# A change to a kernel

A Trainium2 kernel in Tile for eight cores. Each change is traced through the code before it is run; then its result is given, and at the end why.

## The inputs

From the reference program:

~~~python
kernel_name = 'mk_seq_preln_d1_jaxref_r8_197ccc'
~~~

The reference program's inputs, by name, type and shape, before any split over the cores:

~~~text
L0_attn_x: bfloat16 [4, 1024, 128]
L0_attn_Wq: bfloat16 [128, 512]
L0_attn_Wkv: bfloat16 [128, 1024]
L0_attn_Wout: bfloat16 [512, 128]
L0_attn_lambda_q1: bfloat16 [32]
L0_attn_lambda_k1: bfloat16 [32]
L0_attn_lambda_q2: bfloat16 [32]
L0_attn_lambda_k2: bfloat16 [32]
L0_attn_gamma: bfloat16 [64]
L0_ffn_sim_matrix: bfloat16 [128, 16]
L0_ffn_gates: bfloat16 [16]
L0_ffn_q_proj: bfloat16 [16, 128, 64]
L0_ffn_k_proj: bfloat16 [16, 128, 64]
L0_ffn_v_proj: bfloat16 [16, 128, 64]
L0_ffn_o_proj: bfloat16 [16, 64, 128]
~~~

## The kernel

This version passes the check below.

~~~python
import math
from collections import deque
from contextlib import ExitStack
import numpy as np
import concourse.bass as bass
import concourse.tile as tile
from concourse import mybir
from concourse.libnrt import (
    PhysicalAddress,
    get_dma_mask_from_physical,
    logical_to_physical_core_id,
)
F32 = mybir.dt.float32
BF = mybir.dt.bfloat16
AF = mybir.ActivationFunctionType
OP = mybir.AluOpType
LAMBDA_INIT = 0.8 - 0.6 * math.exp(-0.3 * 1)
NPASS = 4
NEG = -1e30
BIG = 1e30
def input_shard_spec():
    return {}
def _phys(arm, rank):
    first = arm.logical - arm.logical % 8
    return logical_to_physical_core_id(first + rank, arm.node_id_4, trn_type="TRN2")
def kernel(tc, ins, outs):
    nc = tc.nc
    out = outs[0]
    x = ins["L0_attn_x"]
    with ExitStack() as es:
        const = es.enter_context(tc.sbuf_pool(name="const", bufs=1))
        work = es.enter_context(tc.sbuf_pool(name="work", bufs=2))
        fwork = es.enter_context(tc.sbuf_pool(name="fwork", bufs=3))
        ppool = es.enter_context(tc.sbuf_pool(name="ppool", bufs=4))
        psS = es.enter_context(tc.psum_pool(name="psS", bufs=3))
        psA = es.enter_context(tc.psum_pool(name="psA", bufs=1))
        psM = es.enter_context(tc.psum_pool(name="psM", bufs=1))
        def sbank(shape, dt, name):
            return psS.tile(shape, dt, name=name, tag="S")
        def mbank(shape, dt, name):
            return psM.tile(shape, dt, name=name, tag="m")
        pid = nc.sync.partition_id()
        bidx = pid // 2
        par = pid % 2
        x5 = x.rearrange("b (i p two) c -> b two p i c", i=4, two=2, p=128)
        xq = const.tile([128, 4, 128], BF, name="xq")
        xo = const.tile([128, 4, 128], BF, name="xo")
        src = x5[bass.ds(bidx, 1), bass.ds(par, 1)].rearrange("b t p i c -> (b t p) i c")
        nc.sync.dma_start(out=xq[:], in_=src)
        src = x5[bass.ds(bidx, 1), bass.ds(1 - par, 1)].rearrange("b t p i c -> (b t p) i c")
        nc.sync.dma_start(out=xo[:], in_=src)
        wq = const.tile([128, 512], BF, name="wq")
        wkv = const.tile([128, 1024], BF, name="wkv")
        nc.scalar.dma_start(out=wq[:], in_=ins["L0_attn_Wq"][:, :])
        nc.scalar.dma_start(out=wkv[:], in_=ins["L0_attn_Wkv"][:, :])
        ptab = nc.inline_tensor(
            np.stack([np.full((128,), NEG, np.float32), np.zeros((128,), np.float32)]),
            name="ptab",
        )
        pb32 = const.tile([128, 128], F32, name="pb32")
        nc.sync.dma_start(
            out=pb32[:], in_=ptab[bass.ds(par, 1), :].rearrange("a c -> (a c)").partition_broadcast(128)
        )
        lamv = const.tile([128, 4, 32], BF, name="lamv")
        for i, n in enumerate(["q1", "k1", "q2", "k2"]):
            nc.sync.dma_start(
                out=lamv[:, i, :], in_=ins["L0_attn_lambda_" + n][:].partition_broadcast(128)
            )
        gcol = const.tile([128, 1], BF, name="gcol")
        for i in range(2):
            nc.sync.dma_start(
                out=gcol[64 * i : 64 * i + 64, :], in_=ins["L0_attn_gamma"][:].unsqueeze(1)
            )
        wout = const.tile([128, 4, 128], BF, name="wout")
        nc.sync.dma_start(
            out=wout[:], in_=ins["L0_attn_Wout"].rearrange("(a p) c -> p a c", p=128)
        )
        simt = const.tile([128, 16], BF, name="simt")
        nc.sync.dma_start(out=simt[:], in_=ins["L0_ffn_sim_matrix"][:, :])
        gat = const.tile([128, 16], BF, name="gat")
        nc.sync.dma_start(out=gat[:], in_=ins["L0_ffn_gates"][:].partition_broadcast(128))
        wqk2 = const.tile([128, 16, 2, 64], BF, name="wqk2")
        wv2 = const.tile([128, 16, 64], BF, name="wv2")
        wo2 = const.tile([128, 8, 128], BF, name="wo2")
        nc.sync.dma_start(out=wqk2[:, :, 0, :], in_=ins["L0_ffn_q_proj"].rearrange("e c d -> c e d"))
        nc.sync.dma_start(out=wqk2[:, :, 1, :], in_=ins["L0_ffn_k_proj"].rearrange("e c d -> c e d"))
        nc.sync.dma_start(out=wv2[:], in_=ins["L0_ffn_v_proj"].rearrange("e c d -> c e d"))
        nc.sync.dma_start(
            out=wo2[:],
            in_=ins["L0_ffn_o_proj"].rearrange("e d c -> (e d) c").rearrange("(j p) c -> p j c", p=128),
        )
        ident = const.tile([128, 128], BF, name="ident")
        phalf = const.tile([128, 16], F32, name="phalf")
        nhalf = const.tile([128, 16], F32, name="nhalf")
        pexp = const.tile([128, 2], F32, name="pexp")
        warm = const.tile([128, 1], F32, name="warm")
        ones = const.tile([128, 128], BF, name="ones")
        hmask = const.tile([128, 2], F32, name="hmask")
        V = const.tile([128, 8, 8, 65], BF, name="V")
        gath = [const.tile([128, 8, 128], BF, name=f"gath{p}") for p in range(NPASS)]
        kv = [const.tile([128, 256], BF, name=f"kv{p}") for p in range(NPASS)]
        kvr = [const.tile([128, 256], BF, name=f"kvr{p}") for p in range(NPASS)]
        trib = const.tile([128, 128], BF, name="trib")
        sel = const.tile([16, 16, 128], BF, name="sel")
        sel2 = const.tile([16, 8, 2, 64], BF, name="sel2")
        def early_consts():
            nc.vector.memset(ident[:], 0.0)
            nc.vector.memset(phalf[:], 0.5)
            nc.vector.memset(nhalf[:], -0.5)
            nc.vector.memset(pexp[:, 0:1], 0.5)
            nc.vector.memset(pexp[:, 1:2], -0.5)
            nc.vector.memset(ones[:], 1.0)
            for g in range(4):
                nc.vector.memset(hmask[32 * g : 32 * g + 32, g % 2 : g % 2 + 1], 1.0)
                nc.vector.memset(hmask[32 * g : 32 * g + 32, 1 - g % 2 : 2 - g % 2], 0.0)
            nc.gpsimd.affine_select(
                out=ident[:], in_=ident[:], compare_op=OP.not_equal, fill=1.0, base=0,
                pattern=[[-1, 128]], channel_multiplier=1,
            )
            nc.scalar.activation(warm[:], phalf[:, 0:1], AF.Exp)
            nc.gpsimd.memset(V[:, :, :, 64:65], 1.0)
        def late_consts():
            nc.gpsimd.memset(trib[:], 0.0)
            nc.gpsimd.affine_select(
                out=trib[:], in_=trib[:], compare_op=OP.is_ge, fill=NEG, base=0,
                pattern=[[1, 128]], channel_multiplier=-1,
            )
            nc.gpsimd.memset(sel[:], 0.0)
            nc.gpsimd.affine_select(
                out=sel[:], in_=sel[:], compare_op=OP.not_equal, fill=1.0, base=0,
                pattern=[[-1, 16], [0, 128]], channel_multiplier=1,
            )
            nc.gpsimd.memset(sel2[:], 0.0)
            nc.gpsimd.affine_select(
                out=sel2[:], in_=sel2[:], compare_op=OP.not_equal, fill=1.0, base=0,
                pattern=[[-2, 8], [-1, 2], [0, 64]], channel_multiplier=1,
            )
            for p in range(NPASS):
                nc.gpsimd.memset(kv[p][64:128, 128:256], 0.0)
        rwd = [nc.dram_tensor(f"rwd{p}", [16, 128], BF) for p in range(NPASS - 1)]
        hT = const.tile([128, 8, 128], BF, name="hT")
        tp8 = psA.tile([128, 8, 128], BF, name="tp8", tag="acc")
        def ln_stats(xt, st, mv, rstd, i0):
            for i in range(i0, i0 + 2):
                nc.vector.bn_stats(out=st[:, i, :], in_=xt[:, i, :])
            for i in range(i0, i0 + 2):
                nc.vector.bn_aggr(out=mv[:, i, :], in_=st[:, i, :])
            nc.vector.tensor_scalar(
                rstd[:, i0 : i0 + 2], mv[:, i0 : i0 + 2, 1], 1e-5, None, op0=OP.add
            )
            nc.gpsimd.tensor_tensor(
                rstd[:, i0 : i0 + 2], rstd[:, i0 : i0 + 2], nhalf[:, 0:2], OP.pow
            )
        def ln_tiles(half):
            return [
                const.tile([128, 4, 6], F32, name=f"st{half}"),
                const.tile([128, 4, 2], F32, name=f"mv{half}"),
                const.tile([128, 4], F32, name=f"rstd{half}"),
            ]
        def ln_apply(xt, half, mv, rstd, h, i):
            nc.vector.tensor_scalar(
                h[:, i, :], xt[:, i, :], mv[:, i, 0:1], rstd[:, i : i + 1],
                op0=OP.subtract, op1=OP.mult,
            )
            nc.tensor.transpose(tp8[:, 4 * half + i, :], h[:, i, :], ident[:])
        def ht_evac(b0, n, eng):
            eng(hT[:, b0 : b0 + n, :], tp8[:, b0 : b0 + n, :])
        QT = [const.tile([128, 2, 4, 128], BF, name=f"QT{p}") for p in range(NPASS)]
        KT = [const.tile([128, 8, 128], BF, name=f"KT{c}") for c in range(4)]
        def proj_q(ps, p, c0):
            for c in range(c0, c0 + 2):
                nc.tensor.matmul(
                    ps[:, c - c0, :], wq[:, c * 128 : c * 128 + 128], hT[:, p, :],
                    start=True, stop=True, skip_group_check=True,
                )
        def proj_kx(ps, c, b0, n):
            nc.tensor.matmul(
                ps, wkv[:, c * 128 : c * 128 + 128],
                hT[:, b0 : b0 + n, :].rearrange("c b t -> c (b t)"), start=True, stop=True,
                skip_group_check=True,
            )
        def evac_kx(ps, c, b0, n):
            nc.vector.tensor_copy(KT[c][:, b0 : b0 + n, :].rearrange("p a t -> p (a t)"), ps)
        def proj_vx(ps, c, b0, n):
            for kk in range(n):
                nc.tensor.matmul(
                    ps[:, kk * 128 : kk * 128 + 128], hT[:, b0 + kk, :],
                    wkv[:, 512 + c * 128 : 512 + c * 128 + 128],
                    start=True, stop=True, skip_group_check=True,
                )
        def evac_vx(ps, c, b0, n):
            nc.vector.tensor_copy(
                V[:, b0 : b0 + n, 2 * c : 2 * c + 2, 0:64],
                ps.rearrange("p (k h d) -> p k h d", k=n, h=2),
            )
        accS = [const.tile([128, 8, 2, 65], F32, name=f"accS{i}") for i in range(2)]
        Ss = {}
        Ps = {}
        accs = [None]
        def qk(n, j):
            p, c = UNITS[n // 2]
            g = n % 2
            S = sbank([128, 2, 512], F32, "S")
            Ss[n, j] = S
            for kk in range(4):
                for b in range(2):
                    rows = slice(64 * b, 64 * b + 64)
                    nc.tensor.matmul(
                        S[:, b, kk * 128 : kk * 128 + 128], KT[c][rows, 4 * g + kk, :],
                        QT[p][rows, j, c, :], start=True, stop=True, skip_group_check=True,
                    )
        def ex(n, j):
            P = ppool.tile([128, 2, 4, 128], BF, name="P")
            Ps[n, j] = P
            S = Ss.pop((n, j))
            nc.scalar.activation(
                P[:].rearrange("p b m q -> p b (m q)"), S[:], AF.Exp, scale=32.0 ** -0.5
            )
        def pvmm(n, j):
            p, c = UNITS[n // 2]
            g = n % 2
            P = Ps.pop((n, j))
            if g == 0 and j == 0:
                t = psA.tile([128, 512], F32, name="acc", tag="acc")
                accs[0] = t[:, 0:260].rearrange("p (b j d) -> p b j d", b=2, j=2)
            for b in range(2):
                for kk in range(4):
                    nc.tensor.matmul(
                        accs[0][:, b, j, :], P[:, b, kk, :], V[:, 4 * g + kk, 2 * c + b, :],
                        start=(g == 0 and j == 0 and b == 0 and kk == 0),
                        stop=(g == 1 and kk == 3), skip_group_check=True,
                    )
        early_consts()
        for p in range(NPASS):
            nc.vector.memset(gath[p][:], 0.0)
        groups = [list(range(8))]
        cc = es.enter_context(
            tc.collective(
                replica_groups=groups,
                shared_outs=[t[:] for t in gath] + [t[:] for t in kvr],
                sems=2 * NPASS,
            )
        )
        def arms():
            return tc.SwitchCoreId([mybir.EngineType.Pool], n=256)
        def send(dst_ap, src_ap, arm, rank, sem):
            ph = _phys(arm, rank)
            pa = PhysicalAddress.from_phys(ph)
            mask = get_dma_mask_from_physical(arm.pa.phys, ph)
            cc.remote_dma(
                dst_ap, src_ap, remote_sem=sem, pid=pa.pnc, routing_id=arm.pa.rid,
                dma_engine_mask=mask,
            )
        def n_engines(arm, src_rank, dst_rank):
            return bin(get_dma_mask_from_physical(_phys(arm, src_rank), _phys(arm, dst_rank))).count("1")
        nlam = const.tile([128, 1], F32, name="nlam")
        woutg = const.tile([128, 4, 128], BF, name="woutg")
        simn = const.tile([128, 16], BF, name="simn")
        sig = const.tile([128, 16], F32, name="sig")
        parb = const.tile([128, 128], BF, name="parb")
        def derived():
            lprod = const.tile([128, 2, 32], F32, name="lprod")
            nc.vector.tensor_tensor(lprod[:, 0, :], lamv[:, 0, :], lamv[:, 1, :], OP.mult)
            nc.vector.tensor_tensor(lprod[:, 1, :], lamv[:, 2, :], lamv[:, 3, :], OP.mult)
            lsum = const.tile([128, 2], F32, name="lsum")
            nc.vector.tensor_reduce(lsum[:], lprod[:], mybir.AxisListType.X, OP.add)
            lexp = const.tile([128, 2], F32, name="lexp")
            yield -2
            nc.scalar.activation(lexp[:], lsum[:], AF.Exp)
            yield -3
            nc.vector.tensor_tensor(nlam[:], lexp[:, 1:2], lexp[:, 0:1], OP.subtract)
            nc.vector.tensor_scalar(nlam[:], nlam[:], -LAMBDA_INIT, None, op0=OP.add)
            gsc = const.tile([128, 1], F32, name="gsc")
            nc.vector.tensor_scalar(gsc[:], gcol[:], 1.0 - LAMBDA_INIT, None, op0=OP.mult)
            nc.vector.tensor_scalar(woutg[:], wout[:], gsc[:], None, op0=OP.mult)
            sgx = const.tile([128, 16], F32, name="sgx")
            nc.vector.tensor_scalar(sgx[:], gat[:], -1.0, 80.0, op0=OP.mult, op1=OP.min)
            yield -2
            nc.scalar.activation(sgx[:], sgx[:], AF.Exp)
            sqf = const.tile([128, 16], F32, name="sqf")
            nc.vector.tensor_tensor(sqf[:], simt[:], simt[:], OP.mult)
            sq = const.tile([128, 16], BF, name="sq")
            nc.vector.tensor_copy(sq[:], sqf[:])
            yield 2
            cps = mbank([128, 16], F32, "cps")
            nc.tensor.matmul(cps[:], ones[:], sq[:], start=True, stop=True)
            cn = const.tile([128, 16], F32, name="cn")
            nc.vector.tensor_scalar(cn[:], cps[:], 1e-24, None, op0=OP.max)
            nc.gpsimd.tensor_tensor(cn[:], cn[:], nhalf[:], OP.pow)
            nc.vector.tensor_scalar(sgx[:], sgx[:], 1.0, None, op0=OP.add)
            nc.vector.reciprocal(sig[:], sgx[:])
            yield -5
            nc.vector.tensor_tensor(simn[:], simt[:], cn[:], OP.mult)
            pd = const.tile([128, 128], F32, name="pd")
            nc.vector.tensor_tensor(pd[:], ident[:], pb32[:], OP.mult)
            nc.vector.tensor_tensor(parb[:], trib[:], pd[:], OP.add)
            yield 1
        def projq_gen(p):
            ps = mbank([128, 4, 128], F32, "pq")
            proj_q(ps[:, 0:2, :], p, 0)
            proj_q(ps[:, 2:4, :], p, 2)
            for j in range(2):
                nc.vector.tensor_scalar(
                    QT[p][:, j, :, :], ps[:], hmask[:, j : j + 1], None, op0=OP.mult
                )
            yield 2
        attn_n = [const.tile([128, 8, 64], BF, name=f"attn_n{i}") for i in range(2)]
        def norm(p, h0, G, tail):
            A = accS[p % 2]
            eng = nc.vector if tail else nc.gpsimd
            O1 = A[:, h0 : h0 + G, 0, 0:64]
            O2 = A[:, h0 : h0 + G, 1, 0:64]
            r = work.tile([128, G, 2], F32, name=f"r{G}")
            nc.vector.reciprocal(r[:], A[:, h0 : h0 + G, :, 64])
            nc.vector.tensor_scalar(r[:, :, 1], r[:, :, 1], nlam[:], None, op0=OP.mult)
            att = work.tile([128, G, 64], F32, name=f"att{G}")
            t2 = work.tile([128, G, 64], F32, name=f"t2{G}")
            eng.tensor_tensor(att[:], O1, r[:, :, 0:1].to_broadcast([128, G, 64]), OP.mult)
            eng.tensor_tensor(t2[:], O2, r[:, :, 1:2].to_broadcast([128, G, 64]), OP.mult)
            eng.tensor_tensor(att[:], att[:], t2[:], OP.add)
            eng.tensor_tensor(t2[:], att[:], att[:], OP.mult)
            yield -(4 if G == 4 else 3)
            ms = work.tile([128, G], F32, name=f"ms{G}")
            nc.vector.tensor_reduce(ms[:], t2[:], mybir.AxisListType.X, OP.add)
            nc.gpsimd.tensor_tensor(ms[:], ms[:], phalf[:, 0:G], OP.pow)
            yield -2
            nc.vector.tensor_scalar(ms[:], ms[:], 0.125, 1e-8, op0=OP.mult, op1=OP.add)
            nc.vector.reciprocal(ms[:], ms[:])
            nc.vector.tensor_tensor(
                attn_n[p % 2][:, h0 : h0 + G, :], att[:],
                ms[:].unsqueeze(2).to_broadcast([128, G, 64]), OP.mult,
            )
            yield 1
        x1s = {}
        def ffn(p, tail):
            def bank(shape, dt, name):
                return sbank(shape, dt, name) if tail else mbank(shape, dt, name)
            an = attn_n[p % 2][:].rearrange("p h d -> p (h d)")
            x1 = fwork.tile([128, 128], F32, name="x1")
            tp = bank([128, 4, 128], BF, "atp")
            for ch in range(4):
                nc.tensor.transpose(tp[:, ch, :], an[:, ch * 128 : ch * 128 + 128], ident[:])
            aT = fwork.tile([128, 4, 128], BF, name="aT")
            nc.vector.tensor_copy(aT[:], tp[:])
            yield 1
            op = bank([128, 128], F32, "op")
            for ch in range(4):
                nc.tensor.matmul(op[:], aT[:, ch, :], woutg[:, ch, :], start=(ch == 0), stop=(ch == 3))
            nc.vector.tensor_tensor(x1[:], op[:], xq[:, p, :], OP.add)
            st = fwork.tile([128, 6], F32, name="st2")
            nc.vector.bn_stats(out=st[:], in_=x1[:])
            mv = fwork.tile([128, 2], F32, name="mv2")
            nc.vector.bn_aggr(out=mv[:], in_=st[:])
            rs = fwork.tile([128, 2], F32, name="rs")
            nc.vector.tensor_scalar(rs[:, 0:1], mv[:, 1:2], 1e-5, None, op0=OP.add)
            nc.vector.reciprocal(rs[:, 0:1], rs[:, 0:1])
            nc.vector.scalar_tensor_tensor(
                rs[:, 1:2], mv[:, 1:2], 128.0, rs[:, 0:1], op0=OP.mult, op1=OP.mult
            )
            nc.vector.tensor_scalar(rs[:, 1:2], rs[:, 1:2], 1e-24, None, op0=OP.max)
            nc.gpsimd.tensor_tensor(rs[:], rs[:], pexp[:], OP.pow)
            yield -2
            h2 = fwork.tile([128, 128], BF, name="h2")
            nc.vector.tensor_scalar(
                h2[:], x1[:], mv[:, 0:1], rs[:, 0:1], op0=OP.subtract, op1=OP.mult
            )
            yield 1
            tp = bank([128, 128], BF, "h2t")
            nc.tensor.transpose(tp[:], h2[:], ident[:])
            h2T = fwork.tile([128, 128], BF, name="h2T")
            nc.vector.tensor_copy(h2T[:], tp[:])
            yield 1
            lg = bank([128, 16], F32, "lg")
            nc.tensor.matmul(lg[:], h2T[:], simn[:], start=True, stop=True)
            L = fwork.tile([128, 24], F32, name="L")
            nc.vector.memset(L[:, 16:24], NEG)
            nc.vector.scalar_tensor_tensor(
                L[:, 0:16], lg[:], rs[:, 1:2], sig[:], op0=OP.mult, op1=OP.subtract
            )
            mx = fwork.tile([128, 8], F32, name="mx")
            nc.vector.max(out=mx[:], in_=L[:, 0:16])
            ia = fwork.tile([128, 2], F32, name="ia")
            nc.vector.tensor_scalar(ia[:, 0:1], mx[:, 0:1], 0.0, None, op0=OP.is_le)
            nc.vector.tensor_scalar(ia[:, 1:2], mx[:, 0:1], 0.0, None, op0=OP.max)
            w = fwork.tile([128, 16], F32, name="w")
            nc.vector.tensor_scalar(
                w[:], L[:, 0:16], 0.0, ia[:, 1:2], op0=OP.max, op1=OP.subtract
            )
            tk = fwork.tile([128, 8], F32, name="tk")
            nc.vector.memset(tk[:, 2:8], NEG)
            nc.vector.tensor_copy(tk[:, 0:2], mx[:, 0:2])
            rp = fwork.tile([128, 24], F32, name="rp")
            nc.vector.match_replace(
                out=rp[:], in_to_replace=tk[:], in_values=L[:], imm_value=BIG
            )
            mk = fwork.tile([128, 16], F32, name="mk")
            nc.vector.tensor_scalar(
                mk[:], rp[:, 0:16], BIG, ia[:, 0:1], op0=OP.is_equal, op1=OP.mult
            )
            nc.vector.scalar_tensor_tensor(
                mk[:], L[:, 0:16], 0.0, mk[:], op0=OP.is_gt, op1=OP.max
            )
            yield -2
            nc.scalar.activation(w[:], w[:], AF.Exp)
            yield -2
            ws = fwork.tile([128, 1], F32, name="ws")
            nc.vector.scalar_tensor_tensor(
                w[:], w[:], 1.0, mk[:], op0=OP.mult, op1=OP.mult, accum_out=ws[:]
            )
            nc.vector.reciprocal(ws[:], ws[:])
            rw = fwork.tile([128, 16], BF, name="rw")
            nc.vector.tensor_scalar(rw[:], w[:], ws[:], None, op0=OP.mult)
            yield 1
            tr = bank([16, 128], BF, "tr")
            nc.tensor.transpose(tr[:], rw[:], ident[:])
            rwT = fwork.tile([16, 128], BF, name="rwT")
            nc.vector.tensor_copy(rwT[:], tr[:])
            yield 1
            hsT = fwork.tile([128, 16, 128], BF, name="hsT")
            rwb2 = fwork.tile([128, 8, 128], BF, name="rwb2")
            if tail:
                for e0 in range(0, 16, 4):
                    ps = bank([128, 4, 128], F32, "rwb")
                    for e in range(4):
                        nc.tensor.matmul(ps[:, e, :], sel[:, e0 + e, :], rwT[:], start=True, stop=True)
                    nc.vector.tensor_tensor(
                        hsT[:, e0 : e0 + 4, :], ps[:],
                        h2T[:].unsqueeze(1).to_broadcast([128, 4, 128]), OP.mult,
                    )
                for e0 in range(0, 8, 4):
                    ps = bank([128, 4, 128], F32, "rwb")
                    for e in range(4):
                        nc.tensor.matmul(
                            ps[:, e, :], sel2[:, e0 + e, :, :].rearrange("p a d -> p (a d)"), rwT[:],
                            start=True, stop=True,
                        )
                    nc.scalar.copy(rwb2[:, e0 : e0 + 4, :], ps[:])
            else:
                nc.sync.dma_start(out=rwd[p][:, :], in_=rwT[:])
                rwb = fwork.tile([128, 16, 128], BF, name="rwbS")
                nc.sync.dma_start(
                    out=rwb[:].rearrange("p e t -> p (e t)"),
                    in_=rwd[p][:, :].rearrange("e t -> (e t)").partition_broadcast(128),
                )
                rv = rwd[p][:, :].rearrange("(j two) t -> two j t", two=2)
                for k in range(2):
                    nc.sync.dma_start(
                        out=rwb2[64 * k : 64 * k + 64, :, :], in_=rv[k].partition_broadcast(64)
                    )
                yield -7
                for e0 in range(0, 16, 8):
                    nc.vector.tensor_tensor(
                        hsT[:, e0 : e0 + 8, :], rwb[:, e0 : e0 + 8, :],
                        h2T[:].unsqueeze(1).to_broadcast([128, 8, 128]), OP.mult,
                    )
                    yield (-1 if e0 == 0 else 1)
            kq = bank([128, 192], F32, "kq")
            for e in range(16):
                nc.tensor.matmul(
                    kq[:, 0:128], wqk2[:, e, :, :].rearrange("p a d -> p (a d)"), hsT[:, e, :],
                    start=(e == 0), stop=(e == 15), skip_group_check=True,
                )
            if not tail:
                yield 1
            for e in range(16):
                nc.tensor.matmul(
                    kq[:, 128:192], hsT[:, e, :], wv2[:, e, :],
                    start=(e == 0), stop=(e == 15), skip_group_check=True,
                )
            q2T = fwork.tile([128, 128], BF, name="q2T")
            nc.vector.tensor_copy(kv[p][0:64, 128:256], kq[64:128, 0:128])
            nc.vector.tensor_copy(
                kv[p][:, 0:128].rearrange("p (a d) -> p a d", a=2),
                kq[:, 128:192].unsqueeze(1).to_broadcast([128, 2, 64]),
            )
            nc.vector.tensor_copy(q2T[:], kq[:, 0:128])
            for arm in arms():
                me = arm.logical % 8
                send(kvr[p][:], kv[p][:], arm, me ^ 1, cc.sems[p])
            yield -3
            for arm in arms():
                me = arm.logical % 8
                cc.wait_inc(cc.sems[p], n_engines(arm, me ^ 1, me), acquire=[kvr[p][:]])
            yield 1
            blocks = [(kv, p)] + [(s_, j) for j in range(p) for s_ in (kv, kvr)] + [(kvr, p)]
            nb_ = len(blocks)
            P2 = fwork.tile([128, 8, 128], BF, name="P2")
            S2t = {}
            CH = 4
            chunks = [blocks[i : i + CH] for i in range(0, nb_ - 1, CH)]
            if len(chunks[-1]) and chunks[-1][-1] == (kvr, p):
                chunks[-1] = chunks[-1][:-1]
            chunks.append([(kvr, p)])
            bi = 0
            for ch in chunks:
                if not ch:
                    continue
                S2 = bank([128, CH * 128], F32, "S2")
                for k, (s_, j) in enumerate(ch):
                    diag = j == p
                    nc.tensor.matmul(
                        S2[:, k * 128 : k * 128 + 128], s_[j][:, 128:256], q2T[:],
                        start=True, stop=True, skip_group_check=True,
                    )
                    if diag:
                        nc.tensor.matmul(
                            S2[:, k * 128 : k * 128 + 128], ident[:],
                            (trib if s_ is kv else parb)[:], start=False, stop=True,
                            skip_group_check=True,
                        )
                nc.scalar.activation(
                    P2[:, bi : bi + len(ch), :].rearrange("p a q -> p (a q)"),
                    S2[:, 0 : len(ch) * 128], AF.Exp, scale=0.125,
                )
                bi += len(ch)
                yield 1
            pv = bank([128, 130], F32, "pv")
            for bi, (s_, j) in enumerate(blocks):
                nc.tensor.matmul(
                    pv[:, 0:128], s_[j][:, 0:128], P2[:, bi, :],
                    start=(bi == 0), stop=(bi == nb_ - 1), skip_group_check=True,
                )
                nc.tensor.matmul(
                    pv[:, 128:129], P2[:, bi, :], ones[:, 0:1],
                    start=False, stop=(bi == nb_ - 1), skip_group_check=True,
                )
            rl = fwork.tile([128, 1], F32, name="rl")
            pvb = fwork.tile([128, 128], BF, name="pvb")
            nc.vector.tensor_copy(pvb[:], pv[:, 0:128])
            nc.vector.reciprocal(rl[:], pv[:, 128:129])
            mxT = fwork.tile([128, 8, 128], BF, name="mxT")
            for e0 in range(0, 8, 4):
                nc.vector.tensor_tensor(
                    mxT[:, e0 : e0 + 4, :], rwb2[:, e0 : e0 + 4, :],
                    pvb[:].unsqueeze(1).to_broadcast([128, 4, 128]), OP.mult,
                )
            yield 1
            o2 = bank([128, 128], F32, "o2")
            for j in range(8):
                nc.tensor.matmul(
                    o2[:], mxT[:, j, :], wo2[:, j, :], start=(j == 0), stop=(j == 7)
                )
            ob = gath[p][:, 0, :]
            nc.vector.scalar_tensor_tensor(ob, o2[:], rl[:], x1[:], op0=OP.mult, op1=OP.add)
            for arm in arms():
                me = arm.logical % 8
                if me != 0:
                    send(gath[p][:, me, :], ob, arm, 0, cc.sems[NPASS + p])
                else:
                    cc.wait_inc(
                        cc.sems[NPASS + p], sum(n_engines(arm, s, 0) for s in range(1, 8)),
                        acquire=[gath[p][:]],
                    )
            ov = out.rearrange("b (i p two) c -> i p b (two c)", i=4, two=2, p=128)
            nc.sync.dma_start(
                out=ov[p], in_=gath[p][:].rearrange("p (b two) c -> p b (two c)", two=2)
            )
            yield 1
        bg = []
        def hook():
            used = False
            for g in list(bg):
                g[0] -= 1
                if g[0] <= 0 and not (used and g[2]):
                    try:
                        used = used or g[2]
                        lag = next(g[1])
                        g[0] = abs(lag)
                        g[2] = lag > 0
                    except StopIteration:
                        bg.remove(g)
        def add(g, psum=True, front=False):
            e = [0, g, psum]
            bg.insert(0, e) if front else bg.append(e)
            return e
        def kv_gens():
            yield from projq_gen(1)
            for c in range(1, 4):
                for g in range(2):
                    ps = mbank([128, 512], F32, "pk")
                    proj_kx(ps[:], c, 4 * g, 4)
                    evac_kx(ps[:], c, 4 * g, 4)
                    yield 1
                    ps = mbank([128, 512], F32, "pvv")
                    proj_vx(ps[:], c, 4 * g, 4)
                    evac_vx(ps[:], c, 4 * g, 4)
                    yield 1
        UNITS = [(0, 0), (1, 0), (0, 1), (1, 1), (0, 2), (0, 3), (1, 2), (1, 3)]
        UNITS += [(2, c) for c in range(4)] + [(3, c) for c in range(4)]
        E = mybir.EngineType
        LAST = {1: (0, 4), 2: (4, 2), 3: (6, 2)}
        with tc.manual_schedule(engines={E.PE, E.Activation, E.DVE, E.Pool}):
            st0, mv0, rstd0 = ln_tiles(0)
            st1, mv1, rstd1 = ln_tiles(1)
            h0 = const.tile([128, 4, 128], BF, name="h0")
            h1 = const.tile([128, 4, 128], BF, name="h1")
            ln_stats(xq, st0, mv0, rstd0, 0)
            ln_stats(xq, st0, mv0, rstd0, 2)
            ln_apply(xq, 0, mv0, rstd0, h0, 0)
            ln_apply(xq, 0, mv0, rstd0, h0, 1)
            ht_evac(0, 2, nc.scalar.copy)
            ln_stats(xo, st1, mv1, rstd1, 0)
            ln_apply(xq, 0, mv0, rstd0, h0, 2)
            ln_apply(xq, 0, mv0, rstd0, h0, 3)
            ht_evac(2, 2, nc.scalar.copy)
            qps = sbank([128, 2, 512], F32, "qps")
            kps = sbank([128, 2, 512], F32, "kps")
            proj_q(qps[:, 0, 0:256].rearrange("p (c t) -> p c t", c=2), 0, 0)
            proj_q(qps[:, 0, 256:512].rearrange("p (c t) -> p c t", c=2), 0, 2)
            proj_kx(kps[:, 0, 0:256], 0, 0, 2)
            proj_kx(kps[:, 0, 256:512], 0, 2, 2)
            proj_vx(qps[:, 1, :], 0, 0, 4)
            def qevac(j, c0, n):
                nc.scalar.activation(
                    QT[0][:, j, c0 : c0 + n, :].rearrange("p c t -> p (c t)"),
                    qps[:, 0, c0 * 128 : (c0 + n) * 128], AF.Identity, scale=hmask[:, j : j + 1],
                )
            qevac(0, 0, 1)
            qevac(1, 0, 1)
            evac_kx(kps[:, 0, :], 0, 0, 4)
            qk(0, 0)
            ln_stats(xo, st1, mv1, rstd1, 2)
            qevac(0, 1, 3)
            qevac(1, 1, 3)
            ln_apply(xo, 1, mv1, rstd1, h1, 0)
            ln_apply(xo, 1, mv1, rstd1, h1, 1)
            ht_evac(4, 2, nc.vector.tensor_copy)
            ln_apply(xo, 1, mv1, rstd1, h1, 2)
            ln_apply(xo, 1, mv1, rstd1, h1, 3)
            ht_evac(6, 2, nc.vector.tensor_copy)
            ex(0, 0)
            proj_kx(kps[:, 1, 0:256], 0, 4, 2)
            proj_kx(kps[:, 1, 256:512], 0, 6, 2)
            evac_kx(kps[:, 1, :], 0, 4, 4)
            qk(0, 1)
            evac_vx(qps[:, 1, :], 0, 0, 4)
            vps = mbank([128, 512], F32, "vps")[:]
            proj_vx(vps, 0, 4, 4)
            evac_vx(vps, 0, 4, 4)
            late_consts()
            add(kv_gens())
            add(derived(), False)
            NR = 8 * NPASS
            norms = {p: [] for p in range(NPASS)}
            def chain(p, c, others):
                yield from norm(p, *LAST[c], False)
                while any(o in bg for o in others):
                    yield -1
                yield from ffn(p, False)
            def evac_acc(n):
                p, c = UNITS[n // 2]
                if n % 2 == 0:
                    return
                nc.vector.tensor_copy(accS[p % 2][:, 2 * c : 2 * c + 2, :, :], accs[0])
                if p == NPASS - 1:
                    if c in LAST:
                        for _ in norm(p, *LAST[c], True):
                            pass
                elif c == 3:
                    add(chain(p, c, norms[p]), False)
                elif c in LAST:
                    norms[p].append(add(norm(p, *LAST[c], False), False, True))
            for n in range(NR):
                p, c = UNITS[n // 2]
                g = n % 2
                if n > 0:
                    ex(n, 0)
                ex(n, 1)
                if n + 1 < NR:
                    qk(n + 1, 0)
                    qk(n + 1, 1)
                if c == 0 and g == 0 and p in (2 - 1, 2):
                    add(projq_gen(p + 1), True, True)
                if g == 1:
                    hook()
                    pvmm(n - 1, 1)
                    pvmm(n, 0)
                    hook()
                else:
                    if n > 0:
                        pvmm(n - 1, 1)
                        evac_acc(n - 1)
                    hook()
                    pvmm(n, 0)
                    hook()
            pvmm(NR - 1, 1)
            evac_acc(NR - 1)
        bg.append([0, ffn(NPASS - 1, True), True])
        while bg:
            for g in list(bg):
                try:
                    next(g[1])
                except StopIteration:
                    bg.remove(g)
~~~

## The check

Each version is built for the chip and then run in the instruction-level simulator with its race detector on. The run must end, and the outputs must be finite and agree with the reference within bounds. A version can fail by a data race, a semaphore race, a deadlock, NaN or inf, wrong values, a read of memory that it has not written, or a refusal by the build. The simulator fills memory that was never written with NaN and refuses most reads of bytes that still belong to an earlier tile. Tile gives a tile its slot at its first write; tiles of one tag take their slots in the order in which the code first writes them, while other ready work may be reordered; a deadlock over slots is found when the kernel is built. The race detector takes semaphore waits and drains, with what follows from them, as order. Queue order serves between TensorE's matmuls and transposes, except in the row-tile case below; on another engine it does not order a compute instruction's write after an earlier compute instruction's read, whatever the distance. It also counts as data races, when nothing orders them, two engines on one PSUM bank and 32-partition quadrant, reads included; two matmuls from different row tiles of one tiling mode into one bank and quadrant; and two Pool instructions in which different Q7 cores both read or both write the same 16 partitions, the cores being counted from each operand's start partition. A wait on an engine's compute instruction covers its earlier compute instructions. Most reads of SBUF or PSUM bytes last written under another tensor's name are refused, padding included.

## Change 1, to the kernel above

~~~diff
--- before.py
+++ after.py
@@ -90,10 +90,10 @@
             in_=ins["L0_ffn_o_proj"].rearrange("e d c -> (e d) c").rearrange("(j p) c -> p j c", p=128),
         )
         ident = const.tile([128, 128], BF, name="ident")
-        phalf = const.tile([128, 16], F32, name="phalf")
-        nhalf = const.tile([128, 16], F32, name="nhalf")
-        pexp = const.tile([128, 2], F32, name="pexp")
-        warm = const.tile([128, 1], F32, name="warm")
+        epsc = const.tile([128, 2], F32, name="epsc")
+        def act_pow(out, in_, expo, bias=0.0, scale=1.0):
+            nc.scalar.activation(out, in_, AF.Ln, bias=bias, scale=scale)
+            nc.scalar.activation(out, out, AF.Exp, scale=expo)
         ones = const.tile([128, 128], BF, name="ones")
         hmask = const.tile([128, 2], F32, name="hmask")
         V = const.tile([128, 8, 8, 65], BF, name="V")
@@ -105,10 +105,6 @@
         sel2 = const.tile([16, 8, 2, 64], BF, name="sel2")
         def early_consts():
             nc.vector.memset(ident[:], 0.0)
-            nc.vector.memset(phalf[:], 0.5)
-            nc.vector.memset(nhalf[:], -0.5)
-            nc.vector.memset(pexp[:, 0:1], 0.5)
-            nc.vector.memset(pexp[:, 1:2], -0.5)
             nc.vector.memset(ones[:], 1.0)
             for g in range(4):
                 nc.vector.memset(hmask[32 * g : 32 * g + 32, g % 2 : g % 2 + 1], 1.0)
@@ -117,7 +113,9 @@
                 out=ident[:], in_=ident[:], compare_op=OP.not_equal, fill=1.0, base=0,
                 pattern=[[-1, 128]], channel_multiplier=1,
             )
-            nc.scalar.activation(warm[:], phalf[:, 0:1], AF.Exp)
+            nc.scalar.preload_act_table_set("natural_log_exp_and_others")
+            nc.vector.memset(epsc[:, 0:1], 1e-5)
+            nc.vector.memset(epsc[:, 1:2], 1e-30)
             nc.gpsimd.memset(V[:, :, :, 64:65], 1.0)
         def late_consts():
             nc.gpsimd.memset(trib[:], 0.0)
@@ -145,12 +143,7 @@
                 nc.vector.bn_stats(out=st[:, i, :], in_=xt[:, i, :])
             for i in range(i0, i0 + 2):
                 nc.vector.bn_aggr(out=mv[:, i, :], in_=st[:, i, :])
-            nc.vector.tensor_scalar(
-                rstd[:, i0 : i0 + 2], mv[:, i0 : i0 + 2, 1], 1e-5, None, op0=OP.add
-            )
-            nc.gpsimd.tensor_tensor(
-                rstd[:, i0 : i0 + 2], rstd[:, i0 : i0 + 2], nhalf[:, 0:2], OP.pow
-            )
+            act_pow(rstd[:, i0 : i0 + 2], mv[:, i0 : i0 + 2, 1], -0.5, bias=epsc[:, 0:1])
         def ln_tiles(half):
             return [
                 const.tile([128, 4, 6], F32, name=f"st{half}"),
@@ -286,10 +279,11 @@
             nc.tensor.matmul(cps[:], ones[:], sq[:], start=True, stop=True)
             cn = const.tile([128, 16], F32, name="cn")
             nc.vector.tensor_scalar(cn[:], cps[:], 1e-24, None, op0=OP.max)
-            nc.gpsimd.tensor_tensor(cn[:], cn[:], nhalf[:], OP.pow)
             nc.vector.tensor_scalar(sgx[:], sgx[:], 1.0, None, op0=OP.add)
             nc.vector.reciprocal(sig[:], sgx[:])
-            yield -5
+            yield -2
+            act_pow(cn[:], cn[:], -0.5)
+            yield -3
             nc.vector.tensor_tensor(simn[:], simt[:], cn[:], OP.mult)
             pd = const.tile([128, 128], F32, name="pd")
             nc.vector.tensor_tensor(pd[:], ident[:], pb32[:], OP.mult)
@@ -319,12 +313,13 @@
             eng.tensor_tensor(t2[:], O2, r[:, :, 1:2].to_broadcast([128, G, 64]), OP.mult)
             eng.tensor_tensor(att[:], att[:], t2[:], OP.add)
             eng.tensor_tensor(t2[:], att[:], att[:], OP.mult)
-            yield -(4 if G == 4 else 3)
+            yield -5
             ms = work.tile([128, G], F32, name=f"ms{G}")
             nc.vector.tensor_reduce(ms[:], t2[:], mybir.AxisListType.X, OP.add)
-            nc.gpsimd.tensor_tensor(ms[:], ms[:], phalf[:, 0:G], OP.pow)
             yield -2
-            nc.vector.tensor_scalar(ms[:], ms[:], 0.125, 1e-8, op0=OP.mult, op1=OP.add)
+            act_pow(ms[:], ms[:], 0.5, bias=epsc[:, 1:2], scale=1.0 / 64.0)
+            yield -2
+            nc.vector.tensor_scalar(ms[:], ms[:], 1e-8, None, op0=OP.add)
             nc.vector.reciprocal(ms[:], ms[:])
             nc.vector.tensor_tensor(
                 attn_n[p % 2][:, h0 : h0 + G, :], att[:],
@@ -332,6 +327,17 @@
             )
             yield 1
         x1s = {}
+        done, sent, stored, kvdone = [], [], [], []
+        ov = out.rearrange("b (i p two) c -> i p b (two c)", i=4, two=2, p=128)
+        def recv(arm, q):
+            cc.wait_inc(
+                cc.sems[NPASS + q], sum(n_engines(arm, r, 0) for r in range(1, 8)),
+                acquire=[gath[q][:]],
+            )
+        def store(q):
+            nc.sync.dma_start(
+                out=ov[q], in_=gath[q][:].rearrange("p (b two) c -> p b (two c)", two=2)
+            )
         def ffn(p, tail):
             def bank(shape, dt, name):
                 return sbank(shape, dt, name) if tail else mbank(shape, dt, name)
@@ -352,14 +358,26 @@
             mv = fwork.tile([128, 2], F32, name="mv2")
             nc.vector.bn_aggr(out=mv[:], in_=st[:])
             rs = fwork.tile([128, 2], F32, name="rs")
-            nc.vector.tensor_scalar(rs[:, 0:1], mv[:, 1:2], 1e-5, None, op0=OP.add)
-            nc.vector.reciprocal(rs[:, 0:1], rs[:, 0:1])
-            nc.vector.scalar_tensor_tensor(
-                rs[:, 1:2], mv[:, 1:2], 128.0, rs[:, 0:1], op0=OP.mult, op1=OP.mult
-            )
-            nc.vector.tensor_scalar(rs[:, 1:2], rs[:, 1:2], 1e-24, None, op0=OP.max)
-            nc.gpsimd.tensor_tensor(rs[:], rs[:], pexp[:], OP.pow)
-            yield -2
+            if tail:
+                act_pow(rs[:, 0:1], mv[:, 1:2], -0.5, bias=epsc[:, 0:1])
+                rsq = fwork.tile([128, 1], F32, name="rsq")
+                nc.vector.tensor_tensor(rsq[:], rs[:, 0:1], rs[:, 0:1], OP.mult)
+                nc.vector.scalar_tensor_tensor(
+                    rs[:, 1:2], mv[:, 1:2], 128.0, rsq[:], op0=OP.mult, op1=OP.mult
+                )
+                nc.vector.tensor_scalar(rs[:, 1:2], rs[:, 1:2], 1e-24, None, op0=OP.max)
+                act_pow(rs[:, 1:2], rs[:, 1:2], -0.5)
+            else:
+                rcp = fwork.tile([128, 1], F32, name="rcp")
+                nc.vector.tensor_scalar(rs[:, 0:1], mv[:, 1:2], 1e-5, None, op0=OP.add)
+                nc.vector.reciprocal(rcp[:], rs[:, 0:1])
+                nc.vector.scalar_tensor_tensor(
+                    rs[:, 1:2], mv[:, 1:2], 128.0, rcp[:], op0=OP.mult, op1=OP.mult
+                )
+                nc.vector.tensor_scalar(rs[:, 1:2], rs[:, 1:2], 1e-24, None, op0=OP.max)
+                yield -2
+                act_pow(rs[:], rs[:], -0.5)
+                yield -2
             h2 = fwork.tile([128, 128], BF, name="h2")
             nc.vector.tensor_scalar(
                 h2[:], x1[:], mv[:, 0:1], rs[:, 0:1], op0=OP.subtract, op1=OP.mult
@@ -474,14 +492,26 @@
                 kq[:, 128:192].unsqueeze(1).to_broadcast([128, 2, 64]),
             )
             nc.vector.tensor_copy(q2T[:], kq[:, 0:128])
+            unsent = [q for q in done if q not in sent]
             for arm in arms():
                 me = arm.logical % 8
                 send(kvr[p][:], kv[p][:], arm, me ^ 1, cc.sems[p])
+                if me != 0:
+                    for q in unsent:
+                        send(gath[q][:, me, :], gath[q][:, 0, :], arm, 0, cc.sems[NPASS + q])
+                elif tail:
+                    for q in sent:
+                        recv(arm, q)
+            if tail:
+                for q in sent:
+                    store(q)
+                stored.extend(sent)
+            sent.extend(unsent)
             yield -3
-            for arm in arms():
-                me = arm.logical % 8
-                cc.wait_inc(cc.sems[p], n_engines(arm, me ^ 1, me), acquire=[kvr[p][:]])
-            yield 1
+            cc.wait_inc(cc.sems[p], 16, acquire=[kvr[p][:]])
+            kvdone.append(p)
+            while any(q not in kvdone for q in range(p)):
+                yield 1
             blocks = [(kv, p)] + [(s_, j) for j in range(p) for s_ in (kv, kvr)] + [(kvr, p)]
             nb_ = len(blocks)
             P2 = fwork.tile([128, 8, 128], BF, name="P2")
@@ -542,19 +572,21 @@
                 )
             ob = gath[p][:, 0, :]
             nc.vector.scalar_tensor_tensor(ob, o2[:], rl[:], x1[:], op0=OP.mult, op1=OP.add)
-            for arm in arms():
-                me = arm.logical % 8
-                if me != 0:
-                    send(gath[p][:, me, :], ob, arm, 0, cc.sems[NPASS + p])
-                else:
-                    cc.wait_inc(
-                        cc.sems[NPASS + p], sum(n_engines(arm, s, 0) for s in range(1, 8)),
-                        acquire=[gath[p][:]],
-                    )
-            ov = out.rearrange("b (i p two) c -> i p b (two c)", i=4, two=2, p=128)
-            nc.sync.dma_start(
-                out=ov[p], in_=gath[p][:].rearrange("p (b two) c -> p b (two c)", two=2)
-            )
+            done.append(p)
+            while tail and len(done) < NPASS:
+                yield 1
+            if tail:
+                for arm in arms():
+                    me = arm.logical % 8
+                    for q in range(NPASS):
+                        if me != 0 and q not in sent:
+                            send(gath[q][:, me, :], gath[q][:, 0, :], arm, 0, cc.sems[NPASS + q])
+                    for q in range(NPASS):
+                        if me == 0 and q not in stored:
+                            recv(arm, q)
+                for q in range(NPASS):
+                    if q not in stored:
+                        store(q)
             yield 1
         bg = []
         def hook():
@@ -588,7 +620,8 @@
         UNITS = [(0, 0), (1, 0), (0, 1), (1, 1), (0, 2), (0, 3), (1, 2), (1, 3)]
         UNITS += [(2, c) for c in range(4)] + [(3, c) for c in range(4)]
         E = mybir.EngineType
-        LAST = {1: (0, 4), 2: (4, 2), 3: (6, 2)}
+        LASTT = {1: (0, 4), 2: (4, 2), 3: (6, 2)}
+        LAST = {1: (0, 4), 3: (4, 4)}
         with tc.manual_schedule(engines={E.PE, E.Activation, E.DVE, E.Pool}):
             st0, mv0, rstd0 = ln_tiles(0)
             st1, mv1, rstd1 = ln_tiles(1)
@@ -653,8 +686,8 @@
                     return
                 nc.vector.tensor_copy(accS[p % 2][:, 2 * c : 2 * c + 2, :, :], accs[0])
                 if p == NPASS - 1:
-                    if c in LAST:
-                        for _ in norm(p, *LAST[c], True):
+                    if c in LASTT:
+                        for _ in norm(p, *LASTT[c], True):
                             pass
                 elif c == 3:
                     add(chain(p, c, norms[p]), False)
@@ -687,8 +720,9 @@
             evac_acc(NR - 1)
         bg.append([0, ffn(NPASS - 1, True), True])
         while bg:
-            for g in list(bg):
+            for g in list(bg) + bg[:-1]:
                 try:
                     next(g[1])
                 except StopIteration:
-                    bg.remove(g)
+                    if g in bg:
+                        bg.remove(g)
~~~

### Trace

1. Hunks in order.
 - Constants: `phalf`, `nhalf`, `pexp`, `warm` go; `epsc` [128,2] F32 and helper `act_pow` (Ln, then Exp on ACT) come.
 - `early_consts`: table preload and two DVE memsets of `epsc`.
 - `ln_stats`: ACT writes `rstd`.
 - `derived`: ACT power of `cn`, with yields -2 and -3.
 - `norm`: ACT root of `ms`, lags 5, 2, 2, 1.
 - New lists `done, sent, stored, kvdone`, plus `recv` and `store`.
 - `ffn`: new `rs` computation with tags `rsq` and `rcp`.
 - Exchange: gathers of older passes go with a later pass's kv send; the kvr wait is a constant 16 outside `arms()`; there is a `kvdone` loop.
 - End of `ffn`: the tail sends, receives and stores what remains.
 - `LAST` becomes {1:(0,4), 3:(4,4)}; `LASTT` keeps the old map. The drain loop steps every generator but the last twice.

2. Removed names. `phalf` was read by `warm` and `norm`, `nhalf` by `ln_stats` and `derived`, `pexp` by `ffn`. All these reads are removed. `epsc` is written in `early_consts()`, which is called before the first `ln_stats`. No unwritten read.

3. Algebra of `act_pow`.
 - `rstd`: exp(-0.5·ln(var+1e-5)), as before.
 - `cn`: clamped at 1e-24, so Ln is finite.
 - `ms`: sqrt(ms/64+1e-30) = 0.125·sqrt(ms), which replaces the old factor 0.125; then +1e-8 and the reciprocal. The same value.
 - Non-tail `rs`: column 0 is var+eps and column 1 is 128·var/(var+eps), clamped; both to -0.5. Formerly column 0 was 1/(var+eps) to +0.5. Equal.
 - Tail: `rsq` = rs0² = 1/(var+eps). Equal.
 The Trainium skill (ScalarE: Activation LUTs) gives `natural_log_exp_and_others` both exp and ln; loads for any missing function are placed by the back end. Errors of a few hundred ulp vanish beside bf16. Operands are SBUF F32 with a [128,1] bias: legal.

4. Does the G=4 second half of `norm` overrun `work` (bufs=2, tag `att4`)? Number the hooks 0..63, two per n; unit u is evacuated just before hook 4u+4.
 - norm(0,0,4): 12, 17, 19, 21.
 - norm(1,0,4): 16, 21, 23, 25.
 - chain 0: 24, 29, 31, 33.
 - chain 1: 32, 37, 39, 41.
 - norm(2,0,4): 40, 45, 47, 49.
 - chain 2: 48, 53, 55, 57.
 - Tail norm at 56: inline.
 At most two are live: (norm 0, norm 1) at 16, (norm 1, chain 0) at 24, (chain 0, chain 1) at 32, (chain 1, norm 2) at 40, (norm 2, chain 2) at 48, (chain 2, tail) at 56. The slots suffice.

5. Is `accS` or `attn_n` overwritten too early? `accS[0]` is rewritten for pass 2 at hook 36; chain 0 read it at 24. `accS[1]` is rewritten at 52; chain 1 read it at 32. `attn_n[0]` is rewritten by norm(2) at 49; ffn(0) transposes it at 35, since projq(3)'s end takes hook 34. `attn_n[1]` gets the tail at 56; ffn(1) transposes at 43. Closed.

6. The one `psM` slot (bufs=1). Only `kq` spans a yield. Chain 0 in hooks: a35, b36, c38, d40, e41, f42, g44, h46, i47, j48, k55, l56, first kq half 57, second half 58, wait 61. Between 57 and 58 chain 1 runs nothing, and chain 2 runs its last norm section at 57, which has no PSUM. `pvmm` and `qk` use other pools. No slot cycle.
 `kv_gens` takes hooks 0 to 16, so `derived` gets its `cps` section at 17, powers at 19, and writes `simn` and `parb` at 22, before chain 0's `lg` at 42.

7. The wait section now follows `yield -3` and, for p=0, falls straight into `S2`. That is a PSUM section run under a non-PSUM label at hook 61. It opens and closes its bank by its own Exp, and no split `kq` is open then. Harmless.

8. State after hook 63: chain 0 has done pv; chain 1 has done j; chain 2 has done c. The drain loop stands outside `with tc.manual_schedule`, so ready work may be reordered.
 - Round 1: c0 o2, done=[0]; c1 k; c2 d; tail a; c0 ends; c1 l; c2 `h2t`.
 - Round 2: c1 first kq half; c2 f; tail op; c1 second kq half and send; c2 g.
 Question: does `lg` between the kq halves deadlock? Its first write waits for the release of kq; kq's remaining matmuls and copies depend on nothing of `lg`, and may run ahead. No cycle.

9. Rounds onward. In round 2 c1 sends gather 0: sent=[0]. Round 4: done=[0,1]. Round 6: c2 sends gather 1: sent=[0,1], then waits sems[2]. Round 8: c2 pv, then the tail reaches its send with done=[0,1], unsent empty; core 0 receives 0 and 1; stores 0 and 1; then c2 finishes, done=[0,1,2]. Round 9: the tail waits sems[3]; `kvdone` has 0, 1, 2. At the end, sends of q=2, 3 and receives of 2, 3, since stored=[0,1]. Each gather is sent once and received once: sems[4..7] each meet one wait of the sum. The loops end; `if g in bg` covers the double step after StopIteration.

10. Gather contents. The source `gath[q][:, 0, :]` is the slot `ob` wrote, not rewritten later. On rank 0 the remote rows land in slots 1..7, and `acquire=[gath[q][:]]` precedes each store. Senders never wait on rank 0's receives: rank 0 sends its kvr[3] before `recv`, in the same arm. No ring of waits.

11. `fwork` (bufs=3). The fourth `x1` (round 2) reuses ffn(0)'s, last read in round 1. The fourth `P2` comes at round 9, after ffn(0) is gone. The fourth `rs` reuses one last read at hook 42. `rcp` and `rsq` are short. The pool grows by a few bytes.

12. `cc.wait_inc(cc.sems[p], 16, ...)` replaces `n_engines(arm, me ^ 1, me)`. Is the mask of a pair always 16 engines? The body of `get_dma_mask_from_physical` is left out. Cores 2k and 2k+1 share an SEngine and the core has 16 SDMA engines, so a full mask is plausible; with fewer the wait would hang. The printed lines show no smaller count.

13. Could the plain wait move before its own send on Pool in the drain? With the same order on both peers that would hang. Pass 0 is in the manual region, so ordered. For passes 1 to 3 the send names `kvr[p][:]` as its destination and the wait acquires the same bytes. How the builder records this is left out; no printed line shows the inversion.

14. Weighing: values are the same algebra, slots and semaphore counts close, and no unordered pair is found. The riskiest new access is the constant-16 wait, with hang as its only failure; the pairing by `me ^ 1` within an SEngine supports it. The forecast is a pass, with a hang as the alternative.

Verdict before the run: it passes the check (chance of passing: 70 in 100).

### Result

The version passed the check.

## Why change 1 passed

A near version read memory that it had not written, or went out of bounds:

~~~text
concourse.bass_interp.WorkerFailure: Worker process crashed during simulation: 7 (exit code 1), 8 (exit code 1)
Worker 7 raised RuntimeError: Attempt to read data for sbuf tensor kv2_159 (id: 30) accessed memory that's partially uninitialized
(The other workers' errors are in this exception's `raised`, and on stderr.)
~~~

From that version to this one:

~~~diff
--- before.py
+++ after.py
@@ -328,5 +328,5 @@
             yield 1
         x1s = {}
-        done, sent, stored = [], [], []
+        done, sent, stored, kvdone = [], [], [], []
         ov = out.rearrange("b (i p two) c -> i p b (two c)", i=4, two=2, p=128)
         def recv(arm, q):
@@ -510,4 +510,7 @@
             yield -3
             cc.wait_inc(cc.sems[p], 16, acquire=[kvr[p][:]])
+            kvdone.append(p)
+            while any(q not in kvdone for q in range(p)):
+                yield 1
             blocks = [(kv, p)] + [(s_, j) for j in range(p) for s_ in (kv, kvr)] + [(kvr, p)]
             nb_ = len(blocks)
@@ -571,4 +574,6 @@
             nc.vector.scalar_tensor_tensor(ob, o2[:], rl[:], x1[:], op0=OP.mult, op1=OP.add)
             done.append(p)
+            while tail and len(done) < NPASS:
+                yield 1
             if tail:
                 for arm in arms():
@@ -716,7 +721,8 @@
         bg.append([0, ffn(NPASS - 1, True), True])
         while bg:
-            for g in list(bg):
+            for g in list(bg) + bg[:-1]:
                 try:
                     next(g[1])
                 except StopIteration:
-                    bg.remove(g)
+                    if g in bg:
+                        bg.remove(g)
~~~

The weakest place is the tail's reading of older passes. For p=3, `blocks` includes `(kv, 2)` and `(kvr, 2)`, read by `s_[j][:, 128:256]`. Tile can order that read after ffn(2)'s writes only if the Python loop emits the writes first.

The tail has fewer yields than pass 2. Recounted for the near version's loop, one step each per round, the tail issues the chunk holding kv[2] in round 10; ffn(2) fills kv[2] in round 11. By then only `memset(kv[p][64:128, 128:256], 0.0)` from `late_consts` has written it. That fits the message's "kv2_159" and "partially uninitialized"; the message names no instruction, but by this count the S2 matmul of that chunk is the only read of kv[2] emitted before those writes, since the tail's `pv` section comes in round 12.

Two edits close this. `for g in list(bg) + bg[:-1]` steps the older generators twice: ffn(2) writes kv[2] and appends to `kvdone` in round 6, and the tail arrives in round 9. `while any(q not in kvdone for q in range(p))` makes this independent of the count: it never has to yield here. The rule, that a read is ordered only after writes already emitted, is Tile's dependency tracking; the message shows the breach.

`cc.wait_inc(cc.sems[p], 16, ...)` only declares a count; later accesses to `kvr[p][:]` wait for it.

On a chip. No chip run of this version is shown, and a pass in the simulator leaves that open.

The trace in hindsight. The forecast was right. Step 9's round count decides it: kv[2] and `kvdone` are complete before the tail's blocks. But it only notes "`kvdone` has 0, 1, 2" and never asks what an early tail would read; step 14 instead ranks the constant 16 as riskiest.

Step 13 is false: a wait moved ahead on Pool "would hang". This `wait_inc` executes nothing and holds no engine; later accesses to `kvr[p][:]` wait.

Step 12 rested on an unprinted mask body. The pass settles in simulation that 16 is met for each pair. Its hooks and rounds in steps 4, 5, 7 and 9 recount correctly.

To carry over. When interleaved generators share buffers and their pace changes, count the rounds to see that each producer's writes are emitted before a faster consumer's reads, or find the gate that forces it.
